# A change to a kernel

A Trainium2 kernel in Tile. Each change is traced through the code before it is run; then its result is given, and at the end why.

## The inputs

From the reference program:

~~~python
kernel_name = 'mk_sandwich_d1_jaxref_r4_06d1b7'
~~~

The reference program's inputs, by name, type and shape:

~~~text
L0_attn_x: float32 [8, 512, 256]
L0_attn_in_proj_w: float32 [1024, 256]
L0_attn_conv_w: float32 [512, 1, 4]
L0_attn_conv_b: float32 [512]
L0_attn_x_proj_w: float32 [33, 512]
L0_attn_dt_proj_w: float32 [512, 1]
L0_attn_dt_proj_b: float32 [512]
L0_attn_A_log: float32 [512, 16]
L0_attn_D: float32 [512]
L0_attn_out_proj_w: float32 [256, 512]
L0_ffn_Wq: float32 [16, 256, 64]
L0_ffn_Wk: float32 [16, 256, 64]
L0_ffn_Wv: float32 [16, 8, 256, 64]
L0_ffn_Wo: float32 [16, 8, 64, 256]
L0_ffn_Wsel_v: float32 [16, 8, 256]
L0_ffn_Wsel_o: float32 [16, 8, 256]
L0_ffn_ln1_g: float32 [256]
L0_ffn_ln1_b: float32 [256]
L0_ffn_ln2_g: float32 [256]
L0_ffn_ln2_b: float32 [256]
L0_ffn_W1: float32 [256, 1024]
L0_ffn_b1: float32 [1024]
L0_ffn_W2: float32 [1024, 256]
L0_ffn_b2: float32 [256]
~~~

## The kernel

This version passes the check below. Lines that stand in the diff are not repeated here, as marked.

~~~python
# ... lines 1 to 4 stand in the diff
from concourse import mybir
from concourse._compat import with_exitstack
from concourse.masks import make_identity
F32 = mybir.dt.float32
AF = mybir.ActivationFunctionType
ALU = mybir.AluOpType
AX = mybir.AxisListType
PSUM = bass.MemoryType.PSUM
P = 128
B, S, D = 8, 512, 256
ND = D // P
NT = S // P
DI, NS, KC = 512, 16, 4
NC = DI // P
NG = 2
H, HP, E, F = 16, 64, 8, 1024
NF = F // P
NROT, BASE = 32, 10000.0
EPS = 1e-5
# ... lines 24 to 79 stand in the diff
    tc: tile.TileContext,
    x: bass.AP,
    m_in: bass.AP,
    m_chan: bass.AP,
    m_x: bass.AP,
    m_dt: bass.AP,
    m_out: bass.AP,
    wqk: bass.AP,
    wv: bass.AP,
    wo: bass.AP,
    wsel: bass.AP,
    w1: bass.AP,
    b1: bass.AP,
    w2: bass.AP,
    rows: bass.AP,
    rope: bass.AP,
    turn: bass.AP,
    out: bass.AP,
):
    nc = tc.nc
    const = ctx.enter_context(tc.tile_pool(name="const", bufs=1))
# ... lines 101 to 112 stand in the diff
        pool = lambda name, bufs, **kw: ctx.enter_context(tc.tile_pool(name=name, bufs=bufs, **kw))
        const = pool("const1", 1)
        wpool = pool("weights", 2)
        seq = pool("seq", 2)
        big = pool("big", 7)
        half = pool("half", 5)
        work = pool("work", 2)
        one = pool("one", 1)
        step = pool("step", 2)
        small = pool("small1", 4)
        psum = pool("psum", 3, space=PSUM)
        psum_a = pool("psum_a", 1, space=PSUM)
        x1_d = [tc.dram_tile([P, NT, D], F32, name=f"x1_d_{b}") for b in range(B)]
        go_d = [tc.dram_tile([H * E, S], F32, name=f"go_d_{b}") for b in range(B)]
# ... lines 127 to 164 stand in the diff
        def to_features(to, frm, name):
            ps = banks(f"ps_tr_{name}")
            for c in range(ND):
                for t in range(NT):
                    nc.tensor.transpose(ps[:, c, bass.ts(t, P)], frm[:, t, bass.ts(c, P)], ident)
            nc.scalar.copy(to, ps)
        das = [const.tile([P, NG, S], F32, name=f"da_{i}") for i in range(2)]
        for da in das:
# ... lines 173 to 191 stand in the diff
                ps = banks(f"ps_in_{b}_{m}")
                for i in range(2):
                    for c in range(ND):
                        nc.tensor.matmul(
                            ps[:, i, :], lhsT=w[:, c, bass.ts(i, P)], rhs=xt[:, c, :],
                            start=(c == 0), stop=(c == ND - 1),
# ... lines 198 to 225 stand in the diff
                    px[: 2 * NS + 1, 0, :], lhsT=w_x[:, m, :], rhs=xc[:, m, :],
                    start=(m == 0), stop=(m == NC - 1),
                )
            pe(3.42)
            bcd = half.tile([2 * NS + 1, S], F32, tag="half", name=f"bcd_{b}")
            nc.scalar.copy(bcd, px[: 2 * NS + 1, 0, :])
            nc.sync.dma_start(out=bc_d[b], in_=bcd)
            row = half.tile([P, S], F32, tag="half", name=f"row_{b}")
            nc.sync.dma_start(
                out=row, in_=bc_d[b][2 * NS : 2 * NS + 1, :].to_broadcast([P, S])
            )
            yield 8.0
            dt = one.tile([P, NC, S], F32, tag="dt", name=f"dt_{b}")
            dtx = one.tile([P, NC, S], F32, tag="dtx", name=f"dtx_{b}")
            us, lns = [], []
            for m in range(0, NC, 2):
                u = big.tile([P, 2, S], F32, tag="big", name=f"u_{b}_{m}")
                for i in range(2):
                    v = dict(scale=w_dt[:, m + i : m + i + 1], bias=chan[:, m + i, DTB : DTB + 1])
                    nc.scalar.activation(u[:, i, :], row, AF.Abs, **v)
                    nc.scalar.activation(dt[:, m + i, :], row, AF.Relu, **v)
                    yield 1.4
                nc.scalar.activation(u, u, AF.Exp, scale=-1.0)
                us.append(u)
                yield 1.1
            for m in range(0, NC, 2):
                lns.append(big.tile([P, 2, S], F32, tag="big", name=f"ln_{b}_{m}"))
                nc.scalar.activation(lns[-1], us[m // 2], AF.Ln, bias=1.0)
            yield 2.5
            for m in range(0, NC, 2):
# ... lines 256 to 271 stand in the diff
                g, m = k // NC * NG, k % NC
                for j in range(NG):
                    nc.scalar.activation(
                        das[k % 2][:, j, 1:S], dt[:, m, 1:S], AF.Exp,
                        scale=decay[:, m, g + j : g + j + 1],
                    )
            def add(k, h, j):
                nc.gpsimd.dma_start(out=xc[:, k % NC, :], in_=h[:, j, :], accum_op=ALU.add)
            scanning.add(b)
            steps = NS // NG * NC
            decays(0)
            hs = {}
            for k in range(steps):
                g, m = k // NC * NG, k % NC
                if m == 0:
                    bt = step.tile([P, NG, S], F32, tag="bt", name=f"bt_{b}_{g}")
                    ct = step.tile([P, NG, S], F32, tag="ct", name=f"ct_{b}_{g}")
                    for to, r in ((bt, g), (ct, NS + g)):
                        nc.sync.dma_start(
                            out=to.rearrange("p n s -> p (n s)"),
                            in_=bc_d[b][r : r + NG, :].rearrange("n s -> (n s)").unsqueeze(0)
# ... lines 293 to 320 stand in the diff
                sz.append(big.tile([P, 2, S], F32, tag="big", name=f"sz_{b}_{m}"))
                nc.scalar.activation(sz[-1], ps, AF.Silu)
# ... lines 323 to 332 stand in the diff
                nc.sync.dma_start(out=w[-1], in_=m_out[:, m : m + 2, :])
            po = banks(f"ps_out_{b}").rearrange("p a (t d) -> p (a t) d", d=D)
            for t in range(NT):
                for m in range(NC):
                    nc.tensor.matmul(
                        po[:, t, :], lhsT=xc[:, m, bass.ts(t, P)], rhs=w[m // 2][:, m % 2, :],
                        start=(m == 0), stop=(m == NC - 1),
                    )
# ... lines 341 to 362 stand in the diff
            for t in range(NT):
                for c in range(ND):
                    nc.tensor.matmul(
                        ps[:, t // 2, bass.ts(t % 2, 2 * H * E)], lhsT=xt[:, c, bass.ts(t, P)],
# ... lines 367 to 420 stand in the diff
                    ps[:, 0, bass.ts(t, P)], gt[:, t].rearrange("p h e -> p (h e)"), ident
                )
            pe(0.6)
            go = half.tile([P, S], F32, tag="half", name=f"go_{b}")
            nc.scalar.copy(go, ps[:, 0, :])
            nc.sync.dma_start(out=go_d[b], in_=go)
            gated.add(b)
        class Pair:
            def __init__(self, b, pair):
                self.b, self.pair, self.id = b, pair, f"{b}_{pair}"
                self.xt, self.gv = state[b]
                self.p, self.og = {}, {}
            def project(self):
                w = wpool.tile([P, 2, ND, P], F32, tag="wqk", name=f"wqk_{self.id}")
                nc.sync.dma_start(out=w, in_=wqk_d[self.pair])
                ps = banks(f"ps_qk_{self.id}")
                for i in range(2):
                    for c in range(ND):
                        nc.tensor.matmul(
                            ps[:, i, :], lhsT=w[:, i, c, :], rhs=self.xt[:, c, :],
# ... lines 441 to 455 stand in the diff
                        nc.gpsimd.dma_start(
                            out=self.qk[to : to + NROT // 2].rearrange("p i s -> p (i s)"),
                            in_=self.sin[frm : frm + NROT // 2].rearrange("p i s -> p (i s)"),
                            accum_op=ALU.add,
                        )
            def scores(self, t):
                if t == 0:
                    self.pt = one.tile([P, 2, NT, S], F32, tag="pt", name=f"pt_{self.id}")
                ps = banks(f"ps_s_{self.id}_{t}")
                for j in range(2):
                    feats = slice(j * HP, j * HP + HP)
                    nc.tensor.matmul(
                        ps[:, j, :], lhsT=self.qk[feats, 0, bass.ts(t, P)], rhs=self.qk[feats, 1, :],
                        start=True, stop=True,
# ... lines 470 to 490 stand in the diff
                    for i in range(NT):
                        nc.tensor.transpose(
# ... lines 493 to 500 stand in the diff
                    self.v = one.tile([P, 2, NT, HP], F32, tag="v", name=f"v_{self.id}")
                j, t = k // 2, k % 2 * 2
                if t == 0:
                    self.wv = wpool.tile([P, ND, E * HP], F32, tag="wv", name=f"wv_{self.id}_{j}")
                    nc.sync.dma_start(out=self.wv, in_=wv[2 * self.pair + j])
                ps = banks(f"ps_v_{self.id}_{k}")
                for i in range(2):
                    for c in range(ND):
                        nc.tensor.matmul(
                            ps[:, i, :], lhsT=self.xt[:, c, bass.ts(t + i, P)],
# ... lines 511 to 519 stand in the diff
                nc.gpsimd.tensor_tensor(ve[:, :, 0:4], ve[:, :, 0:4], ve[:, :, 4:8], ALU.add)
                nc.gpsimd.tensor_tensor(ve[:, :, 0:2], ve[:, :, 0:2], ve[:, :, 2:4], ALU.add)
                nc.gpsimd.tensor_tensor(
                    self.v[:, j, t : t + 2, :], ve[:, :, 0], ve[:, :, 1], ALU.add
                )
            def attend(self):
                po = banks(f"ps_o_{self.id}")
                for t in range(NT):
                    for j in range(2):
                        nc.tensor.matmul(
                            po[j * HP : j * HP + HP, 0, :], lhsT=self.v[:, j, t, :],
                            rhs=self.pt[:, j, t, :], start=(t == 0), stop=(t == NT - 1),
                        )
                pe(4.4)
# ... lines 534 to 540 stand in the diff
                    r = (2 * self.pair + j) * E + 2 * q
                    nc.sync.dma_start(
                        out=gb[j * HP : j * HP + HP].rearrange("p e s -> p (e s)"),
                        in_=go_d[self.b][r : r + 2, :].rearrange("e s -> (e s)")
# ... lines 545 to 551 stand in the diff
                pa, q, i = sums[self.b], k // 2, k % 2
                if i == 0:
                    w = self.wo = wpool.tile(
                        [P, 2, D], F32, tag="wo", name=f"wo_{self.id}_{q}"
                    )
                    for j in range(2):
                        nc.sync.dma_start(
                            out=w[j * HP : j * HP + HP],
                            in_=wo[2 * self.pair + j][:, q, :].rearrange("(i p) d -> p i d", i=2),
                        )
                for c in range(ND):
                    nc.tensor.matmul(
                        pa[:, c, :], lhsT=self.wo[:, i, bass.ts(c, P)], rhs=self.og[q][:, i, :],
                        start=(self.pair == 0 and k == 0),
                        stop=(self.pair == H // 2 - 1 and k == E - 1),
# ... lines 567 to 578 stand in the diff
            ps = ps.rearrange("p a (t d) -> p (a t) d", d=D)
            for t in range(NT):
                for c in range(ND):
                    nc.tensor.transpose(ps[:, t, bass.ts(c, P)], acc[:, c, bass.ts(t, P)], ident)
# ... lines 583 to 603 stand in the diff
                hid = []
                for f in range(0, NF // 2, 2):
                    ps = banks(f"ps_f1_{b}_{k}_{f}")
                    h = big.tile([P, 2, S], F32, tag="big", name=f"hid_{b}_{k}_{f}")
                    for i in range(2):
                        at = k * NF // 2 + f + i
                        for c in range(ND):
                            nc.tensor.matmul(
                                ps[:, i, :], lhsT=w[:, c, bass.ts(f + i, P)], rhs=yt[:, c, :],
                                start=(c == 0), stop=(c == ND - 1),
                            )
                        pe(1.71)
                        nc.scalar.activation(
                            h[:, i, :], ps[:, i, :], AF.Relu, bias=b1_t[:, at : at + 1]
                        )
                    hid.append(h)
                    yield 6.0
                w = big.tile([P, NF // 2, D], F32, tag="big", name=f"w2_{b}_{k}")
                nc.sync.dma_start(out=w, in_=w2[:, k * NF // 2 : (k + 1) * NF // 2, :])
                ps = banks(f"ps_f2_{b}_{k}").rearrange("p a (t d) -> p (a t) d", d=D)
                for t in range(NT):
                    for f in range(NF // 2):
                        nc.tensor.matmul(
                            ps[:, t, :], lhsT=hid[f // 2][:, f % 2, bass.ts(t, P)], rhs=w[:, f, :],
                            start=(f == 0), stop=(f == NF // 2 - 1),
                        )
# ... lines 630 to 652 stand in the diff
                order_of.run(lambda: b in state)
                pairs[b, pair] = Pair(b, pair)
# ... lines 655 to 661 stand in the diff
                    if last:
                        last.add_output(part)
                elif isinstance(part, str):
                    {"v": n.values, "s": n.scores, "t": n.turn_over}[part[0]](int(part[1]))
                else:
                    part()
# ... lines 668 to 676 stand in the diff
            for b in range(B):
                for pair in range(H // 2):
# ... lines 679 to 685 stand in the diff
                    last = now
            order_of.run(lambda: 1 in last.og)
# ... lines 688 to 695 stand in the diff
    ang = inv[:, None] * np.arange(S, dtype=np.float32)[None, :]
    cos, sin = np.ones((HP, S), np.float32), np.zeros((HP, S), np.float32)
    cos[:NROT] = np.tile(np.cos(ang), (2, 1))
    sin[:NROT] = np.tile(np.sin(ang), (2, 1))
    rope = np.stack([np.tile(cos, (2, 1)), np.tile(sin, (2, 1))], 1)
    turn = np.zeros((P, P), np.float32)
    for h in range(2):
        for i in range(half):
            a, b = h * HP + i, h * HP + half + i
            turn[b, a] = -1.0
            turn[a, b] = 1.0
    return rope, turn
def _laid_out(np, v):
    v = {k: np.asarray(a) for k, a in v.items()}
    m = {k[len("L0_attn_"):]: a for k, a in v.items() if k.startswith("L0_attn_")}
    f = {k[len("L0_ffn_"):]: a for k, a in v.items() if k.startswith("L0_ffn_")}
    def blocks(a):
        return np.moveaxis(a.reshape(-1, P, *a.shape[1:]), 0, 1)
    chan = np.concatenate(
        [m["conv_w"][:, 0, :]] + [m[k][:, None] for k in ("conv_b", "dt_proj_b", "D")] + [m["A_log"]], 1
    )
    x_rows = np.concatenate([m["x_proj_w"][1:], m["x_proj_w"][:1]], 0)
    qk = np.stack([f["Wq"], f["Wk"]], 0).reshape(2, H // 2, 2, ND, P, HP)
    qk = qk.transpose(1, 4, 0, 3, 2, 5).reshape(H // 2, P, 2, ND, P)
    wv = f["Wv"].reshape(H, E, ND, P, HP).transpose(0, 3, 2, 1, 4).reshape(H, P, ND, E * HP)
    wo = f["Wo"].reshape(H, E // 2, P, D).transpose(0, 2, 1, 3)
    sel = np.stack([f["Wsel_v"], f["Wsel_o"]], 0).reshape(2 * H * E, D)
    rope, turn = _constants(np)
    return {
        "x": m["x"],
        "m_in": blocks(m["in_proj_w"].T),
        "m_chan": blocks(chan),
        "m_x": blocks(x_rows.T),
        "m_dt": m["dt_proj_w"].reshape(1, DI),
        "m_out": blocks(m["out_proj_w"].T),
        "wqk": qk,
        "wv": wv,
        "wo": wo,
        "wsel": blocks(sel.T),
        "w1": blocks(f["W1"]),
        "b1": blocks(f["b1"]),
        "w2": blocks(f["W2"]),
        "rows": np.concatenate([f[k] for k in ("ln1_g", "ln1_b", "ln2_g", "ln2_b", "b2")])[None],
        "rope": rope,
        "turn": turn,
    }
def kernel(**inputs):
    import numpy as np
    import concourse.bacc as bacc
    from concourse.bass_utils import run_bass_kernel_spmd
    nc = bacc.Bacc("TRN2", target_bir_lowering=False, num_devices=1)
    arrays, args = {}, []
    for name, a in _laid_out(np, inputs).items():
        a = np.ascontiguousarray(a)
        arrays[f"in_{name}_dram"] = a
        dt = mybir.dt.from_np(a.dtype)
        args.append(nc.dram_tensor(f"in_{name}_dram", a.shape, dt, kind="ExternalInput").ap())
    args.append(nc.dram_tensor("out_dram", (B, S, D), F32, kind="ExternalOutput").ap())
    with tile.TileContext(nc) as tc:
        kernel_body(tc, *args)
    r = run_bass_kernel_spmd(nc, [arrays], core_ids=[0])
    return r.results[0]["out_dram"]
~~~

## The check

Each version is built for the chip and then run in the instruction-level simulator with its race detector on. The run must end, and the outputs must be finite and agree with the reference within bounds. A version can fail by a data race, a semaphore race, a deadlock, NaN or inf, wrong values, a read of memory that it has not written, or a refusal by the build. The simulator fills memory that was never written with NaN and refuses most reads of bytes that still belong to an earlier tile. Tile gives a tile its slot at its first write; tiles of one tag take their slots in the order in which the code first writes them, while other ready work may be reordered; a deadlock over slots is found when the kernel is built. The race detector takes semaphore waits and drains, with what follows from them, as order. Queue order serves between TensorE's matmuls and transposes, except in the row-tile case below; on another engine it does not order a compute instruction's write after an earlier compute instruction's read, whatever the distance. It also counts as data races, when nothing orders them, two engines on one PSUM bank and 32-partition quadrant, reads included; two matmuls from different row tiles of one tiling mode into one bank and quadrant; and two Pool instructions in which different Q7 cores both read or both write the same 16 partitions, the cores being counted from each operand's start partition. A wait on an engine's compute instruction covers its earlier compute instructions. Most reads of SBUF or PSUM bytes last written under another tensor's name are refused, padding included.

## Change 1, to the kernel above

~~~diff
--- before.py
+++ after.py
@@ -1,4 +1,5 @@
 import heapq
+import math
 from contextlib import ExitStack
 import concourse.bass as bass
 import concourse.tile as tile
@@ -24,56 +25,83 @@
 X0 = 6.5
 S0 = 0.99849881774
 FAR = 1e30
-STEP, ALONE = 9.6, 4.8
+LEAST = 0.5
+NS_PER_COL = {"tensor_tensor_scan": 2.2, "reciprocal": 6.4, "bn_stats": 1.5}
 MANUAL = {mybir.EngineType.PE, mybir.EngineType.DVE, mybir.EngineType.Activation, mybir.EngineType.Pool}
 CW, CB, DTB, DD, AL = 0, 4, 5, 6, 7
 NCH = AL + NS
 class _Norm:
-    def __init__(self, nc, const, pool):
-        self.nc, self.pool = nc, pool
+    def __init__(self, nc, vector, const, pool):
+        self.nc, self.vector, self.pool = nc, vector, pool
         self.power = const.tile([P, NT], F32, name="minus_half")
         nc.gpsimd.memset(self.power, -0.5)
     def __call__(self, out, rows):
-        nc, n = self.nc, len(rows)
+        nc, vector, n = self.nc, self.vector, len(rows)
         st = self.pool.tile([P, n, 6], F32, tag="ln_st", name="ln_st")
         mv = self.pool.tile([P, n, 2], F32, tag="ln_mv", name="ln_mv")
         rs = self.pool.tile([P, n], F32, tag="ln_rs", name="ln_rs")
         for i, r in enumerate(rows):
-            nc.vector.bn_stats(st[:, i, :], r)
-            nc.vector.bn_aggr(mv[:, i, :], st[:, i, :])
-            yield 0.7
-        nc.vector.tensor_scalar(rs, mv[:, :, 1], EPS, None, ALU.add)
+            vector.bn_stats(st[:, i, :], r)
+            vector.bn_aggr(mv[:, i, :], st[:, i, :])
+            yield 0.0
+        vector.tensor_scalar(rs, mv[:, :, 1], EPS, None, ALU.add)
         nc.gpsimd.tensor_tensor(rs, rs, self.power[:, :n], ALU.pow)
-        yield 2.2
+        yield 1.5
         for i, r in enumerate(rows):
-            nc.vector.tensor_scalar(
+            vector.tensor_scalar(
                 out[:, i, :], r, mv[:, i, 0:1], rs[:, i : i + 1], ALU.subtract, ALU.mult
             )
-            yield 0.7
+            yield 0.1
 class _Order:
     def __init__(self):
-        self.now, self.n, self.queue = 0.0, 0, []
+        self.now, self.n, self.queue, self.rest = 0.0, 0, [], []
+        self.here, self.vec = 0.0, 0.0
     def pe(self, us):
         self.now += us
-    def at(self, time, do):
-        heapq.heappush(self.queue, (time, self.n, do))
+        self.here = self.now
+    def vector(self, us):
+        self.vec = max(self.vec, self.here) + us
+    def after(self, us, do):
+        heapq.heappush(self.queue, (self.here + us, self.n, do))
         self.n += 1
-    def after(self, us, do):
-        self.at(self.now + us, do)
-    def start(self, parts, us=0.0):
-        due = [self.now + us]
-        def go():
-            begin = self.now
-            wait = next(parts, None)
-            if wait is not None:
-                due[0] += wait + self.now - begin
-                self.at(due[0], go)
-        self.at(due[0], go)
+    def then(self, us, do):
+        heapq.heappush(self.queue, (max(self.here, self.vec) + us, self.n, do))
+        self.n += 1
+    def start(self, parts, rank, us=0.0):
+        self.rest.append([self.here + us, rank, parts])
+    def _part(self, r, at):
+        self.here, vec = at, self.vec
+        wait = next(r[2], None)
+        if wait is None:
+            self.rest.remove(r)
+        else:
+            r[0] = max(self.here, self.vec if self.vec > vec else 0.0) + wait
     def run(self, until=None):
-        while self.queue and (self.queue[0][0] <= self.now if until is None else not until()):
-            at, _, do = heapq.heappop(self.queue)
-            self.now = max(self.now, at)
-            do()
+        while until is None or not until():
+            due = self.queue[0][0] if self.queue else self.now + FAR
+            most = min(due, self.now)
+            ready = [r for r in self.rest if r[0] <= most]
+            if ready and self.vec <= most - LEAST:
+                r = min(ready, key=lambda r: r[1])
+                self._part(r, max(r[0], self.vec))
+            elif due <= self.now:
+                self.here = due
+                heapq.heappop(self.queue)[2]()
+            else:
+                self.here = self.now
+                if until is None:
+                    return
+                times = [max(r[0], self.vec + LEAST) for r in self.rest] + [due]
+                self.now = self.here = min(times)
+class _Vector:
+    def __init__(self, engine, order):
+        self.engine, self.order = engine, order
+    def __getattr__(self, name):
+        def traced(*args, **kw):
+            cols = max(math.prod(a.shape[1:]) for a in args if hasattr(a, "shape"))
+            self.order.vector(0.1 + NS_PER_COL.get(name, 1.13) * 1e-3 * cols)
+            return getattr(self.engine, name)(*args, **kw)
+        return traced
 @with_exitstack
 def kernel_body(
     ctx: ExitStack,
@@ -101,12 +129,14 @@
     small = ctx.enter_context(tc.tile_pool(name="small", bufs=3))
     ident = const.tile([P, P], F32, name="ident")
     make_identity(nc, ident)
-    norm = _Norm(nc, const, small)
+    order_of = _Order()
+    vector = _Vector(nc.vector, order_of)
+    norm = _Norm(nc, vector, const, small)
     args = (x, m_in, m_chan, m_x, m_dt, m_out, wqk, wv, wo, wsel, w1, b1, w2, rows, rope, turn)
-    _layers(tc, ident, norm, *args, out)
+    _layers(tc, ident, order_of, vector, norm, *args, out)
 def _layers(
-    tc, ident, norm, x, m_in, m_chan, m_x, m_dt, m_out, wqk, wv, wo, wsel, w1, b1, w2, rows, rope,
-    turn, out,
+    tc, ident, order_of, vector, norm, x, m_in, m_chan, m_x, m_dt, m_out, wqk, wv, wo, wsel, w1,
+    b1, w2, rows, rope, turn, out,
 ):
     nc = tc.nc
     with ExitStack() as ctx:
@@ -127,38 +157,42 @@
         bc_d = [tc.dram_tile([2 * NS + 1, S], F32, name=f"bc_d_{b}") for b in range(B)]
         wqk_d = [tc.dram_tile([P, 2, ND, P], F32, name=f"wqk_d_{i}") for i in range(H // 2)]
         chan = const.tile([P, NC, NCH], F32, name="chan")
-        nc.sync.dma_start(out=chan, in_=m_chan)
         w_x = const.tile([P, NC, 2 * NS + 1], F32, name="w_x")
-        nc.sync.dma_start(out=w_x, in_=m_x)
         w_dt = const.tile([P, NC], F32, name="w_dt")
-        nc.sync.dma_start(out=w_dt, in_=m_dt.rearrange("o (m p) -> p (o m)", p=P))
         decay = const.tile([P, NC, NS], F32, name="decay")
-        nc.scalar.activation(decay, chan[:, :, AL : AL + NS], AF.Exp)
-        nc.vector.tensor_scalar(decay, decay, -1.0, None, ALU.mult)
         w_sel = const.tile([P, ND, 2 * H * E], F32, name="w_sel")
-        nc.sync.dma_start(out=w_sel, in_=wsel)
         angle = const.tile([P, 2, 1, S], F32, name="angle")
-        nc.sync.dma_start(out=angle[:, :, 0, :], in_=rope)
-        half_turn = half.tile([P, P], F32, tag="half", name="half_turn")
-        nc.sync.dma_start(out=half_turn, in_=turn)
         sign = const.tile([P, 1], F32, name="sign")
-        nc.vector.tensor_reduce(sign, half_turn, AX.X, ALU.add)
-        nc.vector.tensor_scalar(angle[:, 1, 0, :], angle[:, 1, 0, :], sign, None, ALU.mult)
         b1_t = const.tile([P, NF], F32, name="b1_t")
-        nc.sync.dma_start(out=b1_t, in_=b1)
         rows_t = const.tile([P, 4, D], F32, name="rows_t")
-        nc.sync.dma_start(
-            out=rows_t.rearrange("p r d -> p (r d)"), in_=rows[:, : 4 * D].to_broadcast([P, 4 * D])
-        )
         g1, o1, g2, o2 = (rows_t[:, i : i + 1, :].to_broadcast([P, NT, D]) for i in range(4))
         order = const.tile([P, E], F32, name="order")
         for e in range(E):
             nc.gpsimd.memset(order[:, e : e + 1], float(E - e))
-        def scale_queries():
+        def first_constants():
+            nc.sync.dma_start(out=chan, in_=m_chan)
+            nc.sync.dma_start(out=w_x, in_=m_x)
+            nc.sync.dma_start(out=w_dt, in_=m_dt.rearrange("o (m p) -> p (o m)", p=P))
+            nc.scalar.activation(decay, chan[:, :, AL : AL + NS], AF.Exp)
+            nc.scalar.mul(decay, decay, -1.0)
+        def later_constants():
+            nc.sync.dma_start(out=w_sel, in_=wsel)
+            nc.sync.dma_start(out=angle[:, :, 0, :], in_=rope)
+            half_turn = half.tile([P, P], F32, tag="half", name="half_turn")
+            nc.sync.dma_start(out=half_turn, in_=turn)
+            nc.sync.dma_start(out=b1_t, in_=b1)
+            nc.sync.dma_start(
+                out=rows_t.rearrange("p r d -> p (r d)"),
+                in_=rows[:, : 4 * D].to_broadcast([P, 4 * D]),
+            )
+            yield 8.0
+            vector.tensor_reduce(sign, half_turn, AX.X, ALU.add)
+            vector.tensor_scalar(angle[:, 1, 0, :], angle[:, 1, 0, :], sign, None, ALU.mult)
             for i in range(H // 2):
                 w = wpool.tile([P, 2, ND, P], F32, tag="wqk", name=f"wqk_s_{i}")
                 nc.sync.dma_start(out=w, in_=wqk[i])
-                nc.vector.tensor_scalar(w[:, 0], w[:, 0], HP**-0.5, None, ALU.mult)
+                yield 6.0
+                nc.scalar.mul(w[:, 0], w[:, 0], HP**-0.5)
                 nc.sync.dma_start(out=wqk_d[i], in_=w)
         def banks(name):
             return psum.tile([P, 2, S], F32, tag="mm", name=name)
@@ -173,19 +207,17 @@
             nc.gpsimd.memset(da[:, :, 0:1], 0.0)
         n = NT * 2 * H
         state = {}
-        order_of = _Order()
-        pe, after = order_of.pe, order_of.after
+        pe, after, then = order_of.pe, order_of.after, order_of.then
         def mamba(b):
             xin = big.tile([P, NT, D], F32, tag="big", name=f"xin_{b}")
             nc.sync.dma_start(out=xin, in_=x[b].rearrange("(t p) d -> p t d", p=P))
             xn = big.tile([P, NT, D], F32, tag="big", name=f"xn_m_{b}")
-            step_us = STEP if b else ALONE
-            yield 0.1
+            yield 5.0
             yield from norm(xn, [xin[:, t, :] for t in range(NT)])
             xt = one.tile([P, ND, S], F32, tag="xt_m", name=f"xt_m_{b}")
             to_features(xt, xn, f"m_{b}")
             pe(1.05)
-            yield 1.5
+            yield 1.2
             def project(m):
                 w = wpool.tile([P, ND, 2 * P], F32, tag="w_m", name=f"w_in_{b}_{m}")
                 nc.sync.dma_start(out=w, in_=m_in[:, :, m * P : (m + 2) * P])
@@ -198,28 +230,31 @@
                         )
                 pe(3.42)
                 return ps
-            xc = one.tile([P, NC, S], F32, tag="xc", name=f"xc_{b}")
             raw = []
             for m in range(0, NC, 2):
                 ps = project(m)
                 raw.append(big.tile([P, 2, S], F32, tag="big", name=f"raw_{b}_{m}"))
                 nc.scalar.copy(raw[-1], ps)
-                yield 1.5
+                yield 1.2
+            while b and b - 1 not in through:
+                yield 1.0
+            xc = one.tile([P, NC, S], F32, tag="xc", name=f"xc_{b}")
             for m in range(NC):
                 src, to = raw[m // 2][:, m % 2, :], xc[:, m, :]
                 tap = lambda k: chan[:, m, CW + k : CW + k + 1]
-                nc.vector.tensor_scalar(
+                vector.tensor_scalar(
                     to, src, tap(KC - 1), chan[:, m, CB : CB + 1], ALU.mult, ALU.add
                 )
                 for k in range(KC - 1):
-                    yield 0.8
+                    yield 0.0
                     late = KC - 1 - k
-                    nc.vector.scalar_tensor_tensor(
+                    vector.scalar_tensor_tensor(
                         to[:, late:], src[:, : S - late], tap(k), to[:, late:], ALU.mult, ALU.add
                     )
-                yield 0.8
+                yield 0.0
+            yield 0.1
             nc.scalar.activation(xc, xc, AF.Silu)
-            yield 4.0
+            yield 3.5
             px = banks(f"ps_x_{b}")
             for m in range(NC):
                 nc.tensor.matmul(
@@ -256,16 +291,16 @@
                 two, u, ln = slice(m, m + 2), us[m // 2], lns[m // 2]
                 for i in range(2):
                     w = half.tile([P, S], F32, tag="half", name=f"w_{b}_{m + i}")
-                    nc.vector.tensor_scalar(w, u[:, i, :], 1.0, 1.0, ALU.add, ALU.subtract)
-                    yield 0.6
-                    nc.vector.tensor_tensor(u[:, i, :], u[:, i, :], w, ALU.subtract)
-                    yield 0.7
-                nc.vector.tensor_tensor(ln, ln, u, ALU.add)
-                yield 1.2
-                nc.vector.tensor_tensor(dt[:, two], dt[:, two], ln, ALU.add)
-                yield 1.2
-                nc.vector.tensor_tensor(dtx[:, two], dt[:, two], xc[:, two], ALU.mult)
-                yield 1.2
+                    vector.tensor_scalar(w, u[:, i, :], 1.0, 1.0, ALU.add, ALU.subtract)
+                    yield 0.0
+                    vector.tensor_tensor(u[:, i, :], u[:, i, :], w, ALU.subtract)
+                    yield 0.0
+                vector.tensor_tensor(ln, ln, u, ALU.add)
+                yield 0.0
+                vector.tensor_tensor(dt[:, two], dt[:, two], ln, ALU.add)
+                yield 0.0
+                vector.tensor_tensor(dtx[:, two], dt[:, two], xc[:, two], ALU.mult)
+                yield 0.1
                 for i in range(2):
                     nc.scalar.mul(xc[:, m + i, :], xc[:, m + i, :], chan[:, m + i, DD : DD + 1])
             def decays(k):
@@ -293,28 +328,30 @@
                             .to_broadcast([P, NG * S]),
                         )
                 h = hs[k] = step.tile([P, NG, S], F32, tag="h", bufs=4, name=f"h_{b}_{k}")
-                nc.vector.tensor_tensor(
+                vector.tensor_tensor(
                     h, bt, dtx[:, m : m + 1, :].to_broadcast([P, NG, S]), ALU.mult
                 )
                 if k:
                     add(k - 1, hs[k - 1], 0)
                 if k > 1:
                     add(k - 2, hs.pop(k - 2), 1)
-                yield step_us * 0.3
-                flat = h.rearrange("p n s -> p (n s)")
-                nc.vector.tensor_tensor_scan(
-                    flat, das[k % 2].rearrange("p n s -> p (n s)"), flat, 0.0, ALU.mult, ALU.add
-                )
                 if k + 1 < steps:
                     decays(k + 1)
-                yield step_us * 0.4
-                nc.vector.tensor_tensor(h, h, ct, ALU.mult)
-                yield step_us * 0.3
+                yield 0.0
+                flat = h.rearrange("p n s -> p (n s)")
+                vector.tensor_tensor_scan(
+                    flat, das[k % 2].rearrange("p n s -> p (n s)"), flat, 0.0, ALU.mult, ALU.add
+                )
+                yield 0.0
+                vector.tensor_tensor(h, h, ct, ALU.mult)
+                yield 0.0
             add(steps - 1, hs[steps - 1], 0)
             add(steps - 2, hs[steps - 2], 1)
             add(steps - 1, hs[steps - 1], 1)
             while b >= 2 and b - 2 not in finished:
-                yield 2.0
+                yield 1.0
+            if b + 1 < B:
+                order_of.start(mamba(b + 1), b + 1)
             sz = []
             for m in range(0, NC, 2):
                 ps = project(NC + m)
@@ -323,10 +360,11 @@
                 yield 1.5
             xin = big.tile([P, NT, D], F32, tag="big", name=f"xin_1_{b}")
             nc.sync.dma_start(out=xin, in_=x[b].rearrange("(t p) d -> p t d", p=P))
-            yield 3.0
+            yield 6.0
             for m in range(0, NC, 2):
-                nc.vector.tensor_tensor(xc[:, m : m + 2], xc[:, m : m + 2], sz[m // 2], ALU.mult)
-                yield 1.3
+                vector.tensor_tensor(xc[:, m : m + 2], xc[:, m : m + 2], sz[m // 2], ALU.mult)
+                yield 0.0
+            yield 0.1
             w = []
             for m in range(0, NC, 2):
                 w.append(wpool.tile([P, 2, D], F32, tag="w_m", name=f"w_out_{b}_{m}"))
@@ -341,22 +379,20 @@
                 pe(1.71)
                 if t == 1:
                     yield 0.0
-            if b + 1 < B:
-                order_of.start(mamba(b + 1), 1.0)
+            through.add(b)
             x1 = big.tile([P, NT, D], F32, tag="big", name=f"x1_{b}")
             nc.scalar.copy(x1, po)
             yield 1.2
             yield from norm(x1, [x1[:, t, :] for t in range(NT)])
-            nc.vector.tensor_tensor(x1, x1, xin, ALU.add)
+            vector.tensor_tensor(x1, x1, xin, ALU.add)
             nc.sync.dma_start(out=x1_d[b], in_=x1)
-            yield 1.3
+            yield 0.0
             xn = big.tile([P, NT, D], F32, tag="big", name=f"xn_{b}")
             yield from norm(xn, [x1[:, t, :] for t in range(NT)])
-            yield 0.5
             xt = seq.tile([P, ND, S], F32, tag="xt", name=f"xt_{b}")
             to_features(xt, xn, f"g_{b}")
             pe(1.05)
-            yield 2.0
+            yield 1.2
             key = big.tile([P, n, E], F32, tag="big", name=f"key_{b}")
             s = big.tile([P, n, E], F32, tag="big", name=f"s_{b}")
             ps = banks(f"ps_sel_{b}")
@@ -367,54 +403,56 @@
                         rhs=w_sel[:, c, :], start=(c == 0), stop=(c == ND - 1),
                     )
             pe(3.42)
+            yield 0.1
             flat = ps.rearrange("p a (n e) -> p (a n) e", e=E)
-            nc.vector.tensor_scalar(key, flat, X0, None, ALU.min)
+            vector.tensor_scalar(key, flat, X0, None, ALU.min)
             nc.scalar.activation(s, flat, AF.Exp, scale=-1.0)
-            yield 1.5
-            nc.vector.tensor_scalar(s, s, 1.0, None, ALU.add)
-            yield 1.2
+            yield 2.5
+            vector.tensor_scalar(s, s, 1.0, None, ALU.add)
+            yield 0.0
             gv = seq.tile([P, NT, H, E], F32, tag="gv", name=f"gv_{b}")
             gt = half.tile([P, NT, H, E], F32, tag="half", name=f"gt_{b}")
             which = "p (t g h) e -> p t g h e"
             for g, to in ((0, gv), (1, gt)):
                 mine = lambda tile: tile.rearrange(which, t=NT, g=2)[:, :, g]
                 sg, kg = mine(s), mine(key)
-                nc.vector.reciprocal(sg, sg)
-                yield 3.3
+                for t in range(NT):
+                    vector.reciprocal(sg[:, t], sg[:, t])
+                    yield 0.0
                 a = half.tile([P, NT, H, E], F32, tag="half", name=f"a_{b}_{g}")
-                nc.vector.tensor_scalar(a, sg, S0, 0.0, ALU.subtract, ALU.max)
-                yield 0.7
-                nc.vector.scalar_tensor_tensor(kg, a, 16.0, kg, ALU.mult, ALU.add)
-                yield 0.7
+                vector.tensor_scalar(a, sg, S0, 0.0, ALU.subtract, ALU.max)
+                yield 0.0
+                vector.scalar_tensor_tensor(kg, a, 16.0, kg, ALU.mult, ALU.add)
+                yield 0.0
                 for k in range(2):
                     hit = half.tile([P, NT, H, E], F32, tag="half", name=f"hit_{b}_{g}_{k}")
                     top = small.tile([P, NT, H], F32, tag="top", bufs=1, name=f"top_{b}_{g}_{k}")
                     wide = top.unsqueeze(3).to_broadcast([P, NT, H, E])
-                    nc.vector.tensor_reduce(top, kg, AX.X, ALU.max)
-                    yield 0.7
-                    nc.vector.tensor_tensor(hit, kg, wide, ALU.is_equal)
-                    yield 0.7
-                    nc.vector.tensor_tensor(
+                    vector.tensor_reduce(top, kg, AX.X, ALU.max)
+                    yield 0.0
+                    vector.tensor_tensor(hit, kg, wide, ALU.is_equal)
+                    yield 0.0
+                    vector.tensor_tensor(
                         hit, hit, order.unsqueeze(1).unsqueeze(1).to_broadcast([P, NT, H, E]),
                         ALU.mult,
                     )
-                    yield 0.7
-                    nc.vector.tensor_reduce(top, hit, AX.X, ALU.max)
-                    yield 0.7
-                    nc.vector.tensor_tensor(hit, hit, wide, ALU.is_equal)
-                    yield 0.7
+                    yield 0.0
+                    vector.tensor_reduce(top, hit, AX.X, ALU.max)
+                    yield 0.0
+                    vector.tensor_tensor(hit, hit, wide, ALU.is_equal)
+                    yield 0.0
                     if k == 0:
-                        nc.vector.scalar_tensor_tensor(kg, hit, -FAR, kg, ALU.mult, ALU.add)
-                        yield 0.7
-                        nc.vector.tensor_tensor(to, sg, hit, ALU.mult)
+                        vector.scalar_tensor_tensor(kg, hit, -FAR, kg, ALU.mult, ALU.add)
+                        yield 0.0
+                        vector.tensor_tensor(to, sg, hit, ALU.mult)
                     else:
-                        nc.vector.tensor_tensor(hit, sg, hit, ALU.mult)
-                        yield 0.7
-                        nc.vector.tensor_tensor(to, to, hit, ALU.add)
-                    yield 0.7
+                        vector.tensor_tensor(hit, sg, hit, ALU.mult)
+                        yield 0.0
+                        vector.tensor_tensor(to, to, hit, ALU.add)
+                    yield 0.0
                 if g == 0:
                     state[b] = xt, gv
-            yield 1.0
+            yield 0.1
             ps = banks(f"ps_go_{b}")
             for t in range(NT):
                 nc.tensor.transpose(
@@ -441,15 +479,17 @@
                             start=(c == 0), stop=(c == ND - 1),
                         )
                 pe(3.42)
+                after(0.05, lambda: self.turned(ps))
+            def turned(self, ps):
                 self.sin = work.tile([P, 2, S], F32, tag="p", name=f"sin_{self.id}")
-                nc.vector.tensor_tensor(
+                vector.tensor_tensor(
                     self.sin, ps, angle[:, 1].to_broadcast([P, 2, S]), ALU.mult
                 )
                 self.qk = one.tile([P, 2, S], F32, tag="qk", name=f"qk_{self.id}")
-                nc.vector.tensor_tensor(
+                vector.tensor_tensor(
                     self.qk, ps, angle[:, 0].to_broadcast([P, 2, S]), ALU.mult
                 )
-                after(2.6, self.rotate)
+                then(0.0, self.rotate)
             def rotate(self):
                 for j in range(0, P, HP):
                     for to, frm in ((j, j + NROT // 2), (j + NROT // 2, j)):
@@ -470,21 +510,23 @@
                     )
                 pe(1.13)
                 low = small.tile([P, 2], F32, tag="low", name=f"low_{self.id}_{t}")
-                nc.vector.tensor_reduce(low, ps, AX.X, ALU.max, negate=True)
                 p = self.p[t] = work.tile([P, 2, S], F32, tag="p", name=f"p_{self.id}_{t}")
                 total = small.tile([P, 2], F32, tag="total", name=f"total_{self.id}_{t}")
+                def lowest():
+                    vector.tensor_reduce(low, ps, AX.X, ALU.max, negate=True)
+                    then(0.0, exponentials)
                 def exponentials():
                     for j in range(2):
                         nc.scalar.activation(
                             p[:, j, :], ps[:, j, :], AF.Exp, bias=low[:, j : j + 1],
                             accum_out=total[:, j : j + 1],
                         )
+                    after(2.0, scaled)
                 def scaled():
-                    nc.vector.reciprocal(total, total)
+                    vector.reciprocal(total, total)
                     for j in range(2):
                         nc.scalar.mul(p[:, j, :], p[:, j, :], total[:, j : j + 1])
-                after(1.3, exponentials)
-                after(3.4, scaled)
+                after(0.05, lowest)
             def turn_over(self, t):
                 pp = banks(f"ps_pt_{self.id}_{t}")
                 for j in range(2):
@@ -493,8 +535,11 @@
                             pp[:, j, bass.ts(i, P)], self.p[t][:, j, bass.ts(i, P)], ident
                         )
                 pe(1.05)
-                nc.scalar.copy(
-                    self.pt[:, :, :, bass.ts(t, P)], pp.rearrange("p j (i q) -> p j i q", q=P)
+                after(
+                    0.05,
+                    lambda: nc.scalar.copy(
+                        self.pt[:, :, :, bass.ts(t, P)], pp.rearrange("p j (i q) -> p j i q", q=P)
+                    ),
                 )
             def values(self, k):
                 if k == 0:
@@ -511,9 +556,12 @@
                             rhs=self.wv[:, c, :], start=(c == 0), stop=(c == ND - 1),
                         )
                 pe(3.42)
+                after(0.05, lambda: self.weighted(k, ps))
+            def weighted(self, k, ps):
+                j, t = k // 2, k % 2 * 2
                 ve = work.tile([P, 2, E, HP], F32, tag="ve", name=f"ve_{self.id}_{k}")
                 gate = self.gv[:, t : t + 2, 2 * self.pair + j, :]
-                nc.vector.tensor_tensor(
+                vector.tensor_tensor(
                     ve, ps.rearrange("p a (e i) -> p a e i", i=HP),
                     gate.unsqueeze(3).to_broadcast([P, 2, E, HP]), ALU.mult,
                 )
@@ -534,7 +582,7 @@
                 self.o = one.tile([P, 1, S], F32, tag="o", name=f"o_{self.id}")
                 nc.scalar.copy(self.o, po[:, 0:1, :])
                 after(0.8, lambda: self.weigh(0))
-                after(2.0, lambda: self.weigh(1))
+                after(0.9, lambda: self.weigh(1))
             def weigh(self, q):
                 gb = wpool.tile([P, 2, S], F32, tag="gb", name=f"gb_{self.id}_{q}")
                 for j in range(2):
@@ -545,7 +593,7 @@
                         .unsqueeze(0).to_broadcast([HP, 2 * S]),
                     )
                 og = self.og[q] = work.tile([P, 2, S], F32, tag="og", name=f"og_{self.id}_{q}")
-                nc.vector.tensor_tensor(og, self.o.to_broadcast([P, 2, S]), gb, ALU.mult)
+                vector.tensor_tensor(og, self.o.to_broadcast([P, 2, S]), gb, ALU.mult)
             def add_output(self, k):
                 if self.pair == 0 and k == 0:
                     sums[self.b] = psum_a.tile([P, ND, S], F32, tag="sum", name=f"ps_a_{self.b}")
@@ -567,12 +615,12 @@
                     )
                 pe(1.71)
                 if i == 1 and q + 2 < E // 2:
-                    self.weigh(q + 2)
+                    after(0.05, lambda: self.weigh(q + 2))
         def feed_forward(b, pa):
             xt, _ = state.pop(b)
             acc = big.tile([P, ND, S], F32, tag="big", name=f"acc_{b}")
-            nc.vector.tensor_tensor(acc, xt, pa, ALU.add)
-            yield 2.0
+            vector.tensor_tensor(acc, xt, pa, ALU.add)
+            yield 0.1
             while b + 2 < B and b + 2 not in scanning:
                 yield 2.0
             ps = banks(f"ps_acc_{b}")
@@ -583,21 +631,19 @@
             pe(1.05)
             y = big.tile([P, NT, D], F32, tag="big", name=f"y_{b}")
             nc.scalar.copy(y, ps)
-            yield 2.0
-            slow = 2.0
-            for wait in norm(y, [y[:, t, :] for t in range(NT)]):
-                yield wait * slow
-            nc.vector.tensor_tensor(y, y, g1, ALU.mult)
-            yield 1.3 * slow
-            nc.vector.tensor_tensor(y, y, o1, ALU.add)
-            yield 1.3 * slow
+            yield 1.2
+            yield from norm(y, [y[:, t, :] for t in range(NT)])
+            vector.tensor_tensor(y, y, g1, ALU.mult)
+            yield 0.0
+            vector.tensor_tensor(y, y, o1, ALU.add)
+            yield 0.1
             yt = big.tile([P, ND, S], F32, tag="big", name=f"yt_{b}")
             to_features(yt, y, f"f_{b}")
             pe(1.05)
-            yield 2.0
+            yield 1.2
             b2 = half.tile([P, 1, D], F32, tag="half", name=f"b2_{b}")
             nc.sync.dma_start(out=b2[:, 0, :], in_=rows[:, 4 * D :].to_broadcast([P, D]))
-            nc.vector.tensor_tensor(y, y, b2.to_broadcast([P, NT, D]), ALU.add)
+            vector.tensor_tensor(y, y, b2.to_broadcast([P, NT, D]), ALU.add)
             for k in range(2):
                 w = big.tile([P, ND, F // 2], F32, tag="big", name=f"w1_{b}_{k}")
                 nc.sync.dma_start(out=w, in_=w1[:, :, k * F // 2 : (k + 1) * F // 2])
@@ -630,23 +676,22 @@
                     pe(1.71)
                     if t == 1:
                         yield 0.0
-                nc.vector.tensor_tensor(y, y, ps, ALU.add)
-                yield 6.0
+                yield 0.1
+                vector.tensor_tensor(y, y, ps, ALU.add)
+                yield 4.0
             z = big.tile([P, NT, D], F32, tag="big", name=f"z_{b}")
             x1 = big.tile([P, NT, D], F32, tag="big", name=f"x1_f_{b}")
             nc.sync.dma_start(out=x1, in_=x1_d[b])
-            for wait in norm(z, [y[:, t, :] for t in range(NT)]):
-                yield wait * slow
-            nc.vector.tensor_tensor(z, z, g2, ALU.mult)
-            yield 1.3 * slow
-            nc.vector.tensor_tensor(z, z, o2, ALU.add)
-            yield 1.3 * slow
-            for wait in norm(z, [z[:, t, :] for t in range(NT)]):
-                yield wait * slow
-            nc.vector.tensor_tensor(z, z, x1, ALU.add)
+            yield from norm(z, [y[:, t, :] for t in range(NT)])
+            vector.tensor_tensor(z, z, g2, ALU.mult)
+            yield 0.0
+            vector.tensor_tensor(z, z, o2, ALU.add)
+            yield 0.0
+            yield from norm(z, [z[:, t, :] for t in range(NT)])
+            vector.tensor_tensor(z, z, x1, ALU.add)
             nc.sync.dma_start(out=out[b].rearrange("(t p) d -> p t d", p=P), in_=z)
             finished.add(b)
-        sums, gated, scanning, finished = {}, set(), set(), set()
+        sums, gated, scanning, finished, through = {}, set(), set(), set(), set()
         def follow(b, pair):
             b, pair = (b, pair + 1) if pair + 1 < H // 2 else (b + 1, 0)
             if b < B:
@@ -655,7 +700,7 @@
                 pairs[b, pair].project()
         def ahead(n, following):
             for part in (
-                "v0", 0, 1, "s0", "v1", "s1", 2, 3, "t0", "s2", "v2", "t1", "s3", 4, 5, "v3", "t2",
+                "v0", "s0", 0, 1, "v1", "s1", 2, 3, "t0", "s2", "v2", "t1", "s3", 4, 5, "v3", "t2",
                 following, 6, "t3", 7,
             ):
                 if isinstance(part, int):
@@ -668,9 +713,11 @@
                 order_of.run()
         last = None
         with tc.manual_schedule(engines=MANUAL):
-            order_of.start(mamba(0))
+            first = mamba(0)
+            order_of.start(first, 0, next(first))
+            first_constants()
             order_of.run(lambda: 0 in scanning)
-            scale_queries()
+            order_of.start(later_constants(), -1)
             order_of.run(lambda: 0 in state)
             pairs = {}
             follow(-1, H // 2 - 1)
@@ -679,7 +726,7 @@
                     now = pairs.pop((b, pair))
                     ahead(now, lambda: follow(b, pair))
                     if pair == 0 and b:
-                        order_of.start(feed_forward(b - 1, sums[b - 1]))
+                        order_of.start(feed_forward(b - 1, sums[b - 1]), -1)
                     order_of.run(lambda: b in gated)
                     now.attend()
                     order_of.run()
@@ -688,8 +735,8 @@
             for k in range(E):
                 last.add_output(k)
                 order_of.run()
-            order_of.start(feed_forward(B - 1, sums[B - 1]))
-            order_of.run(lambda: not order_of.queue)
+            order_of.start(feed_forward(B - 1, sums[B - 1]), -1)
+            order_of.run(lambda: not (order_of.queue or order_of.rest))
 def _constants(np):
     half = NROT // 2
     inv = np.float32(BASE) ** (-np.arange(half, dtype=np.float32) / np.float32(half))
~~~

### Trace

1. Hunks in order.
- Head: `math`, `LEAST`, `NS_PER_COL`. `_Norm` takes `vector`. `_Order` gains a ranked list `rest`, `here` and `vec`. `_Vector` wraps `nc.vector` and adds a cost per call.
- Constants: split into `first_constants` and the generator `later_constants` (tags half and wqk; DRAM `wqk_d`). Two multiplies move to ScalarE.
- `mamba`: `xc` is written after `through` holds b-1. `mamba(b + 1)` starts before the `sz` projections (tags xt_m, w_m, big, half, small). `reciprocal` is split over four `sg[:, t]`.
- Pair: PSUM readers are deferred by `after`/`then` (tags mm, p, qk, ve, pt, og). "s0" moves ahead of parts 0 and 1.
- `feed_forward`: new waits and rank -1. The driver uses the new `start`.

2. The wrapper. `getattr(self.engine, name)(*args, **kw)` passes every operand on. The cost takes `a.shape[1:]` from positional tensors, and every wrapped call has some. `order_of` exists before `norm`. The new `nc.scalar.mul` calls work on SBUF fp32 tiles, which ScalarE reads and writes. This step finds no illegal operand.

3. Constants. Do all bytes have a writer before the first read? `next(first)` traces only the `xin` load and returns 5.0; `first_constants()` then writes `chan`, `w_x`, `w_dt` and `decay` before the conv. `later_constants` starts once 0 is in `scanning`: 8 us plus eight waits of 6 us, about 56 us at rank -1. The scan has 16/2*4 = 32 steps of about 1.26+2.35+1.26 us, about 156 us, before `state[0]`. So `w_sel`, `angle` and all eight `wqk_d` are traced before their readers. Each `w` is used up before the next but one; two wqk slots suffice.

4. First pair, rotation against "s0". Take the PE clock after `project` as 0. `state[0]` was set in the part that also traces the first reciprocal, so `vec` is about -3.0. After v0 the clock is 3.42. Before `turned` (due 0.05), three reciprocals of 0.92 bring `vec` to -0.24. `turned` costs 2*1.257 and gives 2.56; `rotate` is due 2.56, under 3.42. It is traced before "s0", so `qk` is complete.

5. First pair, is `scaled` traced before t0? `last` is None, so 0 to 3 add no PE time. s0 ends at 4.55. v0's `weighted` makes `vec` 4.73; `lowest` makes it 5.98; exponentials run at 5.98; `scaled` is due 7.98. v1 ends at 7.97 and s1 at 9.10. `scaled` is traced in the run after s1, before t0. For t1: exponentials 10.65, `scaled` 12.65, and v2 ends at 14.70. For t2 and t3, `scaled` falls due at 14.59 and 20.19, before t2 and t3 are traced.

6. First pair, t3's copy against `attend`. The copy to `pt` is due 0.05 after t3, and part 7 adds no PE time because `last` is None. If 0 were already in `gated`, `attend` would read columns 384:512 unwritten. So the gate ops must be counted. After the reciprocals, g=1 has 2+7+7 = 16 ops of 0.679. Ops left after each run: v0 15, v1 12, s2 11, v2 9, s3 8, v3 5, following 1. At t3 the clock is 25.82; `turned` of the next pair moves `vec` from 24.32 to 27.33. One op is still untraced, and `gated.add(b)` needs two further parts. `order_of.run(lambda: b in gated)` therefore moves the clock to 25.87 and traces the copy. It closes by a small margin. Every later pair has `last`, so part 7's `pe(1.71)` lets the copy through.

7. Tag big, seven slots. During the tail of b: sz, sz, xin_1 with b+1's xin and xn_m gives 5. After `through`: xin_1 and x1, or x1 and xn, or key and s, with us and lns (4) gives 6. key, s, acc of the feed-forward and those four give 7. The feed-forward itself waits for `b + 2` in `scanning`, after `lns` are dead, and holds about 6; the tail of b+2 waits for `finished`. It fits.

8. Tag half, five slots: gt, a and hit with bcd and row make 5; row is dead before `w`. Norm tags have three buffers for at most mamba b, mamba b+1 and one feed-forward. `seq` tiles of b-1 are released before b+1's by `finished`.

9. Tag xt_m, one slot. Does b+1 write `xt_m` before b's second gate projection? b+1 needs 5 us, then about 6.3 us of norm; b's second projection is due one projection plus 1.5 us after its first, about 4.9 us plus the lag of `here` behind `now`. b also has the smaller rank. An inversion needs a lag above about 6.4 us, while one PE chunk between runs is at most 4.4. No inversion appears.

10. Tag w_m, two slots. Both w_out tiles are live across `if t == 1: yield 0.0`. Could b+1's `project` be traced there? Its DMA would wait for w_out and its matmuls would stand in front of the remaining w_out matmuls, a cycle. With an empty heap, b is ready at `now` and wins by rank. With a heap item due before `now`, `most` can exclude b while b+1 is pending. That needs b+1's projection to be pending in that one window, with `vec` also 0.5 us behind. It stays possible, not shown.

11. Tag mm, three slots. Deferred readers sit on DVE and ACT, and wait on PE work already traced; a blocked PE does not block them unless they stand behind an op that waits on it. A cycle needs all three slots held by tiles with a write or a reader stuck behind the blocked write; the out and f2 tiles, half-written at a `yield`, are kept apart by `scanning`/`finished`. Bank conflicts: tile semaphores remain, and the Trainium skill says to guard PSUM by bank, which separate tiles do.

12. Tags p and og, two slots. p_2's exponentials follow t0, p_3's follow t1, and the next `sin` follows t2. `weigh(q + 2)` is traced one PE part after k odd, before its add at k+3. In the closing loop `run()` follows every add, so og[2] is there before k=4.

13. `run` itself: `self.now = self.here = min(times)` with `vec + LEAST`, then `self.vec <= most - LEAST`. Rounding could lose the last bit where the sum crosses a power of two, and the loop would then repeat without progress. It depends on the exact bits and cannot be settled by hand; a small remaining chance of a hang.

14. Weighing. The riskiest new access is `attend` reading `pt` after t3 in the first pair; the line `order_of.run(lambda: b in gated)` closes it, since one gate op is still untraced. Remaining doubts are the w_m window and the clock rounding, both towards a hang. The forecast is a pass.

Verdict before the run: it passes the check (chance of passing: 64 in 100).

### Result

The version passed the check. It also gave the right result on a Trainium2 chip.

## Why change 1 passed

A near version produced NaN or inf:

~~~text
NonfiniteError: wqk_d_1_128 has 65536 nan elements, 100%
~~~

From that version to this one:

~~~diff
--- before.py
+++ after.py
@@ -718,5 +718,5 @@
             first_constants()
             order_of.run(lambda: 0 in scanning)
-            order_of.start(later_constants(), B)
+            order_of.start(later_constants(), -1)
             order_of.run(lambda: 0 in state)
             pairs = {}
~~~

The riskiest spot is the set of DRAM tiles `wqk_d`. `later_constants` writes them in pieces with a yield before each, and `project` reads `wqk_d[self.pair]`. A read traced before its write gets no dependency on it, so trace order alone decides.

`run` takes `min(ready, key=lambda r: r[1])`. With `order_of.start(later_constants(), -1)` the constants beat `mamba(0)`, which has rank 0, whenever both are ready. They need 8 us plus eight waits of 6 us, about 56 us. The 32 scan steps of `mamba(0)`, about 156 us, come before `state[0]` is set, and the first `project` waits for that.

The near version passed `B`, that is 8. During the scan `mamba(0)` yields 0.0, so it is ready each time DVE falls due and always wins; the constants get only the gaps left by longer waits. The message reports `wqk_d_1_128` with 65536 NaN elements, 100%, which is the whole 128 x 2 x 2 x 128 tile. So pair 1's weights were read before the scaled copy was written; pair 0's copy was likely already there.

The deciding rule is the code's own ranking; the check's NaN fill exposes it.

The trace in hindsight. The forecast was right. Step 3 decided it: the 56 us against 156 us recount holds, and rank -1 makes it binding, though the step never says what a larger rank would do. Step 6's op counts (15, 12, 11, 9, 8, 5, 1) recount correctly.

Step 9 is false in "about 6.3 us of norm": four rows at 0.59, 0.10, the 1.5 wait and four at 0.49 make about 5.9. Its "lag above about 6.4 us" is then about 6.0, still above 4.4.

The pass settles step 10's w_m window and step 13's rounding loop for this build: neither stopped it.

To carry over. When setup writes become a ranked, yielding task beside other tasks, check that its rank lets it finish tracing before the first reader is traced; a task that yields 0.0 after each DVE op starves every larger rank while it does.
